# A change to a kernel

A Trainium2 kernel in raw Bass. Each change is traced through the code before it is run; then its result is given, and at the end why.

## The inputs

The reference program's inputs, by name, type and shape:

~~~text
L0_attn_x: float32 [8, 512, 128]
L0_attn_Wq: float32 [128, 128]
L0_attn_bq: float32 [128]
L0_attn_Wk: float32 [128, 128]
L0_attn_bk: float32 [128]
L0_attn_Wv: float32 [128, 128]
L0_attn_bv: float32 [128]
L0_attn_Wo: float32 [128, 128]
L0_attn_bo: float32 [128]
L0_ffn_Wqkv: float32 [6, 128, 3072]
L0_ffn_q_scale: float32 [6, 64]
L0_ffn_k_scale: float32 [6, 64]
L0_ffn_Wo: float32 [6, 1024, 128]
L0_ffn_ln_g: float32 [6, 128]
L0_ffn_ln_b: float32 [6, 128]
L0_ffn_W1: float32 [6, 128, 682]
L0_ffn_b1: float32 [6, 682]
L0_ffn_W2: float32 [6, 341, 128]
L0_ffn_b2: float32 [6, 128]
L1_attn_Wq: float32 [128, 128]
L1_attn_bq: float32 [128]
L1_attn_Wk: float32 [128, 128]
L1_attn_bk: float32 [128]
L1_attn_Wv: float32 [128, 128]
L1_attn_bv: float32 [128]
L1_attn_Wp: float32 [128, 128]
L1_attn_bp: float32 [128]
L1_ffn_W_r: float32 [128, 128]
L1_ffn_W_k: float32 [128, 128]
L1_ffn_W_v: float32 [128, 128]
L1_ffn_mu_r: float32 [128]
L1_ffn_mu_k: float32 [128]
~~~

## The kernel

This version passes the check below. Parts that the changes do not touch are left out, as marked.

~~~python
import math
from contextlib import ExitStack, contextmanager
import numpy as np
import concourse.bass as bass
from concourse import mybir
F32 = mybir.dt.float32
BF16 = mybir.dt.bfloat16
I32 = mybir.dt.int32
ALU = mybir.AluOpType
ACT = mybir.ActivationFunctionType
AX = mybir.AxisListType
D = 128
NB = 8
T = 512
NT = T // 128
LN_EPS = 1e-5
H = 16
HD = D // H
SPLIT = 3
KROWS = SPLIT * SPLIT * HD
ROWS = KROWS + SPLIT
VW = 32
DEPTH = 6
DH = 64
HALF = DH // 2
INNER = H * DH
WIN = 32
NC = 4
CH = H // NC
KC = T + WIN
DI = int(D * 4 * 2 / 3)
FCH = [128, 128, DI - 256]
MASKED = -1e37
QK_SCALE = 8.0
NVEC = 13
RSQRT_MAGIC = float(0x5F3759DF)
BITS_TO_LOG = -0.5 * math.log(2.0) / 2 ** 23
BITS_BIAS = 0.5 * math.log(2.0) * (127.0 - 0.04304)
# ... lines 39 to 42 left out
    def next(self, sem, n=1):
        count = self.used.get(sem.name, (sem, 0))[1] + n
        self.used[sem.name] = (sem, count)
        return count
    def settle(self, eng):
        for sem, count in self.used.values():
# ... lines 49 to 52 left out
def semaphore_set(nc, prefix):
    with ExitStack() as ctx:
        taken = []
        def sem(name):
            taken.append(ctx.enter_context(nc.semaphore(f"{prefix}_{name}")))
            return taken[-1]
        yield sem
        with nc.Block() as block:
            @block.sync
            def _(sp):
                for s in taken:
                    sp.sem_clear(s)
def rsqrt(nc, v, tally, step, a, t, y):
# ... lines 66 to 68 left out
    for i in range(3):
        v.wait_ge(step, tally.next(step))
        nc.vector.scalar_tensor_tensor(out=t, in0=y, scalar=-0.5, in1=y, op0=ALU.mult, op1=ALU.mult).then_inc(step, 1)
        v.wait_ge(step, tally.next(step))
        nc.vector.tensor_tensor(t, t, a, ALU.mult).then_inc(step, 1)
        v.wait_ge(step, tally.next(step))
        last = nc.vector.scalar_tensor_tensor(out=y, in0=t, scalar=1.5, in1=y, op0=ALU.add, op1=ALU.mult)
# ... lines 76 to 100 stand in the diff
            mean(0)
            for b in range(NB):
                if b + 1 < NB:
                    mean(b + 1)
                pe.wait_ge(squared, b + 1)
                for t in range(NT):
                    last = nc.tensor.matmul(var_ps[:, b * NT + t:b * NT + t + 1], sq[:, b % 2, 128 * t:128 * t + 128],
                                            C["inv"][:, 0:1], start=True, stop=True)
                last.then_inc(var_ready, 1)
            pe.wait_ge(rstd_ready, 1)
            for b in range(NB):
                if b >= 2:
                    pe.wait_ge(bc_used, b - 1)
                for t in range(NT):
                    last = nc.tensor.transpose(bc_ps[b % 2][:, 128 * t:128 * t + 128],
                                               rstd[:, b * NT + t:b * NT + t + 1].to_broadcast([128, 128]), C["ident"][:])
                last.then_inc(bc_ready, 1)
        @block.scalar
        def _(act):
            for b in range(NB):
# ... lines 121 to 133 stand in the diff
            rsqrt(nc, v, tally, step, var[:], tmp[:], rstd[:]).then_inc(rstd_ready, 1)
# ... lines 135 to 148 stand in the diff
        bv = sb("bv", [D, D])
        if rope is not None:
            cos, sin, turn = sb("cos", [D, T]), sb("sin", [D, T]), sb("turn", [D, D])
            rs = sb("rs", [D, 2, T])
        xs = sb("xs", [D, T])
        qk = sb("qk", [D, 2, T])
# ... lines 155 to 157 left out
        ks = [sb(f"ks{i}", [ROWS, H, T], BF16) for i in range(2)]
        vt = [sb(f"vt{i}", [D, NT, H, VW]) for i in range(2)]
# ... lines 160 to 163 left out
        pt = [sb(f"pt{i}", [D, 4, T]) for i in range(2)]
        oe = sb("oe", [D, T])
        rsum = sb("rsum", [D, NT, 4])
        ot = sb("ot", [D, NT, D])
# ... lines 168 to 178 stand in the diff
        pair_act = sem("pair_act")
        pair_dve = [sem("pair_dve0"), sem("pair_dve1")]
        qk_ready = sem("qkready")
        turned = sem("turned")
# ... lines 183 to 185 left out
        pool_step, dve_step = sem("pstep"), sem("dstep")
# ... lines 187 to 190 left out
        s_ready = sem("sready")
# ... lines 192 to 199 left out
        oe_ready = sem("oeready")
        otr_ready = sem("otr")
# ... lines 202 to 208 stand in the diff
        SC = HD ** -0.5
        QK_STEP, ROWS_STEP = (4, 9) if rope is None else (5, 8)
        def program(eng, unit):
# ... lines 212 to 217 left out
            unit(0, NB - 1, NB - 2, NB - 3, NB - 4)
            unit(1, None, NB - 1, NB - 2, NB - 3)
            unit(0, None, None, NB - 1, NB - 2)
# ... lines 221 to 236 stand in the diff
                    h = slice(8 * half, 8 * half + 8)
                    for i in range(SPLIT):
                        r = i * SPLIT * HD
# ... lines 240 to 267 left out
                if m is not None and rope is None:
                    load_rows(0, par)
                seen.settle(sp)
# ... lines 271 to 281 stand in the diff
                seen = Tally()
                def split_rows(wait):
                    pool.wait_ge(rows_ready, seen.next(rows_ready))
                    if wait:
                        pool.wait_ge(rparts_free, seen.next(rparts_free))
                    for i in range(SPLIT):
                        last = nc.gpsimd.tensor_copy(rparts[:, i, :], rows[:] if i == 0 else rleft[:])
                        if i < SPLIT - 1:
                            last.then_inc(pool_step, 1)
                            pool.wait_ge(pool_step, seen.next(pool_step))
                            nc.gpsimd.tensor_tensor(rleft[:], rows[:] if i == 0 else rleft[:], rparts[:, i, :],
                                                    ALU.subtract).then_inc(pool_step, 1)
                            pool.wait_ge(pool_step, seen.next(pool_step))
                    last.then_inc(rows_split, 1)
                    pool.drain().then_inc(rows_used, 1)
                if e is not None:
                    split_rows(True)
                if rope is not None and s is not None:
                    pool.wait_ge(qk_ready, seen.next(qk_ready))
                    pool.wait_ge(sin_ready, seen.next(sin_ready))
                    for a in range(2):
                        nc.gpsimd.tensor_tensor(qk[:, a, :], qk[:, a, :], cos[:], ALU.mult).then_inc(pool_step, 1)
                    for a in range(2):
                        pool.wait_ge(pool_step, seen.next(pool_step))
                        last = nc.gpsimd.tensor_tensor(qk[:, a, :], qk[:, a, :], rs[:, a, :], ALU.add)
                    last.then_inc(rotated, 1)
                if m is not None:
                    split_rows(e is not None)
                seen.settle(pool)
            program(pool, unit)
        @block.scalar
        def _(act):
# ... lines 314 to 357 left out
                seen.next(pv_done, before + (H - 2 if e is not None else 0))
                seen.settle(act)
# ... lines 360 to 372 stand in the diff
                def normalise(g):
                    v.wait_ge(otr_ready, seen.next(otr_ready))
                    o = pair[1][:, 0, :].rearrange("p (t r c) -> p t r c", t=NT, r=4)
                    nc.vector.reciprocal(rsum[:], o[:, :, :, HD]).then_inc(dve_step, 1)
# ... lines 377 to 380 left out
                def split(k):
                    i = k // 2
                    src = qk if i == 0 else left
                    if k > 0:
                        v.wait_ge(split_step, seen.next(split_step))
                    if k % 2 == 0:
                        last = nc.vector.tensor_copy(parts[:, i], src[:])
                    else:
                        last = nc.vector.tensor_tensor(left[:], src[:], parts[:, i], ALU.subtract)
                    last.then_inc(qk_split if k == 2 * SPLIT - 2 else split_step, 1)
# ... lines 391 to 431 left out
        def _(pe):
            pe.wait_ge(loaded_pe, 64 if rope is None else 80)
            due = {0: None, 1: None}
            def unit(par, s, m, e, f):
# ... lines 436 to 469 left out
                        last = nc.tensor.transpose(pair[1][:, 0, 128 * t:128 * t + 128], oe[:, 128 * t:128 * t + 128], C["ident"][:])
# ... lines 471 to 479 left out
                for n in range(H):
# ... lines 481 to 532 left out
                            last = nc.tensor.transpose(pair[0][:, 0, 128 * t:128 * t + 128], ot[:, t, :], C["ident"][:])
# ... lines 534 to 542 left out
                    if e is not None:
                        scores(n, 3)
                        if n % 8 == 7:
                            pe.drain().then_inc(qs_used[n // 8], 1)
                seen.next(exp_done, before + (4 * H - 4 if e is not None else 0))
                if m is None:
                    read(0)
# ... lines 550 to 556 stand in the diff
        sem = ctx.enter_context(semaphore_set(nc, "l"))
        wqkv = [sb(f"wqkv{i}", [D, 3 * INNER]) for i in range(2)]
        qkvec = [sb(f"qkvec{i}", [D, 4]) for i in range(2)]
        wo, w1, w2 = sb("wo", [D, INNER // D, D]), sb("w1", [D, 2 * DI]), sb("w2", [D, 3, D])
        vec = sb("vec", [D, NVEC])
        vec_act = sb("vec_act", [D, NVEC])
        tab = sb("tab", [D, 4, T])
        mask = sb("mask", [D, 2, T], BF16)
# ... lines 565 to 571 stand in the diff
        qn, kn = sb("qn", [D, 2, T]), sb("kn", [D, 2, T])
        kbd = [sb(f"kbd{i}", [D, 2, KC]) for i in range(2)]
        norm = sb("norm", [D, NT * 2 * CH + NT])
# ... lines 575 to 577 left out
        seed_bias = sb("seed_bias", [D, 1])
        NSS = NT * 2 * CH
        rnx = sb("rnx", [D, NSS, HALF])
        p = sb("p", [D, NT * CH, 2 * WIN])
        pt = [sb(f"pt{i}", [D, 2, NT * CH, WIN]) for i in range(2)]
        smax = sb("smax", [D, NT * CH])
# ... lines 584 to 602 stand in the diff
                return nc.Fori(first, end, engines=[eng.engine], hint_back_edge=hinted)
            def layer(par, l, last=False):
                body(par, l, "last layer" if last else "layer", 0, NB - 1)
# ... lines 606 to 614 left out
            body(1, None, None, None, NB - 1)
        def live(c, lag, b, prev):
# ... lines 617 to 643 stand in the diff
                        sp.wait_ge(S["pt_ready"], seen.next(S["pt_ready"]))
                        band, turned = pbd[c % 2], pt[c % 2]
# ... lines 646 to 654 stand in the diff
                        sp.wait_ge(S["kn_ready"], seen.next(S["kn_ready"]))
                        for i in range(2):
# ... lines 657 to 665 stand in the diff
        def _(pool):
            def body(par, l, start, b, prev):
# ... lines 668 to 671 left out
                        nc.gpsimd.tensor_tensor(w, y, y, ALU.mult).then_inc(S["pstep"], 1)
                        pool.wait_ge(S["pstep"], seen.next(S["pstep"]))
                        nc.gpsimd.tensor_tensor(w, w, a, ALU.mult).then_inc(S["pstep"], 1)
                        pool.wait_ge(S["pstep"], seen.next(S["pstep"]))
                        nc.gpsimd.tensor_scalar(w, w, -0.5 * k, 1.5 * k, ALU.mult, ALU.add).then_inc(S["pstep"], 1)
# ... lines 677 to 682 left out
                for c in range(NC):
# ... lines 684 to 701 left out
                    if live(c, 2, b, prev):
                        pool.wait_ge(S["rec_ready"], seen.next(S["rec_ready"]))
                        nc.gpsimd.tensor_tensor(p[:], p[:], srec[:].unsqueeze(2).to_broadcast([D, NT * CH, 2 * WIN]),
                                                ALU.mult).then_inc(S["pn_ready"], 1)
                seen.settle(pool)
            layers(pool, body)
        @block.scalar
# ... lines 709 to 715 stand in the diff
                    act.sem_inc(S["late_act"], -16)
                if b is not None:
                    nc.scalar.activation(xc[:], xs[:, b, 0:T], ACT.Copy).then_inc(S["xc_ready"], 1)
                def seeds(lo, hi, wanted, ready):
                    act.wait_ge(wanted, seen.next(wanted))
                    nc.scalar.activation(seed[:, lo:hi], norm[:, lo:hi].bitcast(I32), ACT.Exp, bias=seed_bias[:],
                                         scale=BITS_TO_LOG).then_inc(ready, 1)
                for c in range(NC):
# ... lines 724 to 735 left out
                    if has_var:
                        act.wait_ge(S["centred"], seen.next(S["centred"]))
                        nc.scalar.activation(fsq[:], xcn[:], ACT.Square).then_inc(S["fsq_ready"], 1)
                    if has_ss and c == 3:
                        seeds(0, NSS, S["norm_ready"], S["seed_ready"])
                    if has_var:
# ... lines 742 to 757 stand in the diff
                        act.wait_ge(S["late_act"], 16)
                    if has_var:
                        act.wait_ge(S["xng_ready"], seen.next(S["xng_ready"]))
                        nc.scalar.activation(xnf[:], xng[:], ACT.Identity, bias=vec_act[:, 9:10]).then_inc(S["xnf_ready"], 1)
# ... lines 762 to 768 left out
                    if c == 3 and prev is not None:
                        seen.settle(act)
                        for i, n in enumerate(FCH):
                            act.wait_ge(S["g_ready"], seen.next(S["g_ready"]))
                            nc.scalar.activation(hid[i][0:n, :], R[(2, 3, 0)[i]][0:n, 0, :], ACT.Gelu,
                                                 bias=vec_act[0:n, 10 + i:11 + i]).then_inc(S["gelu_ready"], 1)
                        nc.scalar.preload_act_table_set("exp_and_others")
                seen.settle(act)
# ... lines 777 to 791 stand in the diff
                seen = Tally()
                if start:
                    if prev is not None:
                        v.sem_inc(S["late_dve"], -16)
# ... lines 796 to 801 left out
                def rotate(a):
                    halves_of_pool(1)
                    squared = S["q_dve"] if a == 0 else S["k_dve"]
# ... lines 805 to 812 left out
                    nc.vector.engine_nop().then_inc(S["r0_dve"] if a == 0 else S["r1_dve"], 1)
                def transpose_p(c):
                    if live(c, 3, b, prev):
                        v.wait_ge(S["pt_free"], seen.next(S["pt_free"]))
# ... lines 817 to 822 stand in the diff
                        v.wait_ge(S["late_dve"], 16)
                    has_ss, has_var = live(c, 1, b, prev), c == 3 and prev is not None
# ... lines 825 to 833 left out
                        nc.vector.tensor_tensor(xs[0:64, prev, 0:T], xs[0:64, prev, 0:T], R[2][0:64, 0, :], ALU.add).then_inc(S["step"], 1)
# ... lines 835 to 838 left out
                        nc.vector.tensor_tensor(xcn[:], xs[:, prev, 0:T], R[2][:, 1, :], ALU.subtract).then_inc(S["centred"], 1)
# ... lines 840 to 855 left out
                        nc.vector.tensor_reduce(out=smax[:], in_=sc, op=ALU.max, axis=AX.X).then_inc(S["step"], 1)
# ... lines 857 to 873 left out
                        nc.vector.tensor_reduce(out=ssum[:], in_=p[:], op=ALU.add, axis=AX.X).then_inc(S["step"], 1)
# ... lines 875 to 895 left out
                            v.sem_inc(S["ffn_done"], 1)
                seen.settle(v)
            layers(v, body)
        @block.tensor
# ... lines 900 to 906 stand in the diff
                seen = Tally()
                if start:
                    if prev is not None:
                        pe.sem_inc(S["late_pe"], -48)
# ... lines 911 to 1060 left out
                if b is None:
                    for i in range(4):
# ... lines 1063 to 1151 stand in the diff
        block = ctx.enter_context(nc.Block())
        @block.gpsimd
        def _(pool):
            nc.gpsimd.memset(C["ident"][:], 0.0).then_inc(step, 1)
            nc.gpsimd.memset(C["inv"][:], 1.0 / D)
# ... lines 1157 to 1174 stand in the diff
             "inv": ctx.enter_context(nc.sbuf_tensor("inv", [D, D], F32))}
        make_constants(nc, C)
        x_in = A["x"].rearrange("d (b t) -> d b t", b=NB)
# ... lines 1178 to 1223 stand in the diff
    return np.cos(freqs).astype(np.float32), np.sin(freqs).astype(np.float32)
def layouts(inputs):
    g = {k: np.asarray(v) for k, v in inputs.items()}
# ... lines 1227 to 1235 left out
    cos, sin = rope_tables(T, HD)
    a["cos1"] = np.repeat(np.repeat(cos, 2, axis=1).T, H, axis=0)
    a["sin1"] = np.repeat(np.repeat(sin, 2, axis=1).T, H, axis=0)
    turn = np.zeros((D, D), np.float32)
# ... lines 1240 to 1243 left out
    qk = w[:, :, :2 * INNER].reshape(DEPTH, D, 2, NC, CH, 2, HALF).transpose(0, 1, 2, 3, 5, 4, 6).reshape(DEPTH, D, 2 * INNER)
# ... lines 1245 to 1247 left out
    w2 = np.zeros((DEPTH, 3 * D, D), np.float32)
    w2[:, :DI] = g["L0_ffn_W2"]
    a["w2"] = w2.reshape(DEPTH, 3, D, D).transpose(0, 2, 1, 3)
    vec = np.zeros((DEPTH, D, NVEC), np.float32)
    for i, n in enumerate(("L0_ffn_q_scale", "L0_ffn_k_scale")):
        for half in range(2):
            vec[:, :, 2 * i + half] = np.tile(g[n][:, HALF * half:HALF * half + HALF], (1, CH))
# ... lines 1255 to 1261 left out
    cos, sin = rope_tables(T, DH)
# ... lines 1263 to 1265 left out
    scale = (base[None, :] ** power[:, None]).astype(np.float32)
    inv = (np.float32(1.0) / scale).astype(np.float32)
    a["tab"] = np.stack([np.tile((m * f).T, (CH, 1)) for f in (scale, inv) for m in (cos, sin)], axis=1)
# ... lines 1269 to 1272 left out
    a["mask"] = np.concatenate([np.tile(m, (1, 2)) for m in tiles], axis=1).astype(np.float32) * np.float32(MASKED)
# ... lines 1274 to 1288 left out
~~~

## The check

Each version is built for the chip and then run in the instruction-level simulator with its race detector on. The run must end, and the outputs must be finite and agree with the reference within bounds. A version can fail by a data race, a semaphore race, a deadlock, NaN or inf, wrong values, a read of memory that it has not written, or a refusal by the build. The simulator fills memory that was never written with NaN and refuses most reads of bytes that still belong to an earlier tile. The race detector takes semaphore waits and drains, with what follows from them, as order. Queue order serves between TensorE's matmuls and transposes, except in the row-tile case below; on another engine it does not order a compute instruction's write after an earlier compute instruction's read, whatever the distance. It also counts as data races, when nothing orders them, two engines on one PSUM bank and 32-partition quadrant, reads included; two matmuls from different row tiles of one tiling mode into one bank and quadrant; and two Pool instructions in which different Q7 cores both read or both write the same 16 partitions, the cores being counted from each operand's start partition. A wait on an engine's compute instruction covers its earlier compute instructions. Most reads of SBUF or PSUM bytes last written under another tensor's name are refused, padding included.

## Change 1, to the kernel above

~~~diff
--- before.py
+++ after.py
@@ -76,25 +76,40 @@
         if i < 2:
             last.then_inc(step, 1)
     return last
-def layernorm_pass(nc, name, C, src, dst_parts):
+def layernorm_pass(nc, name, C, sem, src, xc, sq, dst_parts, arrived=None, added=None, loads=None, fills=None):
     with ExitStack() as ctx:
         def sb(n, shape, dt=F32):
             return ctx.enter_context(nc.sbuf_tensor(f"{name}_{n}", shape, dt))
-        sem = ctx.enter_context(semaphore_set(nc, name))
-        xc = sb("xc", [D, NB, T])
-        sq = sb("sq", [D, 2, T])
         var = sb("var", [D, NB * NT])
         tmp = sb("tmp", [D, NB * NT])
         rstd = sb("rstd", [D, NB * NT])
         mean_ps = [ctx.enter_context(nc.psum_tensor(f"{name}_mean{i}", [D, T], F32)) for i in range(2)]
         var_ps = ctx.enter_context(nc.psum_tensor(f"{name}_varp", [D, NB * NT], F32))
         bc_ps = [ctx.enter_context(nc.psum_tensor(f"{name}_bc{i}", [D, T], F32)) for i in range(2)]
-        mean_ready, centred, squared, var_ready = sem("mean"), sem("centred"), sem("squared"), sem("varr")
-        sq_used, rstd_ready, bc_ready, bc_used, step = sem("squsd"), sem("rstd"), sem("bc"), sem("bcused"), sem("step")
+        mean_ready, centred, squared, var_ready = sem("ln_mean"), sem("ln_centred"), sem("ln_squared"), sem("ln_varr")
+        rstd_ready, bc_ready, bc_used, step = sem("ln_rstd"), sem("ln_bc"), sem("ln_bcused"), sem("ln_step")
+        added_ready = sem("ln_added") if added is not None else None
+        filled = sem("ln_filled") if fills is not None else None
         block = ctx.enter_context(nc.Block())
+        if loads is not None:
+            @block.sync
+            def _(sp):
+                loads(sp)
+        if fills is not None:
+            @block.gpsimd
+            def _(pool):
+                done = 0
+                for fill in fills(pool):
+                    fill.then_inc(filled, 1)
+                    done += 1
+                    pool.wait_ge(filled, done)
         @block.tensor
         def _(pe):
             def mean(b):
+                if arrived is not None:
+                    pe.wait_ge(arrived[b], 16)
+                if added is not None:
+                    pe.wait_ge(added_ready, b + 1)
                 if b >= 2:
                     pe.wait_ge(centred, b - 1)
                 nc.tensor.matmul(mean_ps[b % 2][:], C["inv"][:], src[:, b, :], start=True, stop=True).then_inc(mean_ready, 1)
@@ -121,13 +136,21 @@
                 act.wait_ge(centred, b + 1)
                 if b >= 2:
                     act.wait_ge(var_ready, b - 1)
-                nc.scalar.activation(sq[:, b % 2, :], xc[:, b, :], ACT.Square).then_inc(squared, 1)
+                nc.scalar.activation(sq[:, b % 2, :], xc(b), ACT.Square).then_inc(squared, 1)
         @block.vector
         def _(v):
             tally = Tally()
+            def add(b):
+                if added is not None and b < NB:
+                    for part, y in added(b):
+                        last = nc.vector.tensor_tensor(src[part, b, :], src[part, b, :], y, ALU.add)
+                    v.drain().then_inc(added_ready, 1)
+            add(0)
+            add(1)
             for b in range(NB):
+                add(b + 2)
                 v.wait_ge(mean_ready, b + 1)
-                nc.vector.tensor_tensor(xc[:, b, :], src[:, b, :], mean_ps[b % 2][:], ALU.subtract).then_inc(centred, 1)
+                nc.vector.tensor_tensor(xc(b), src[:, b, :], mean_ps[b % 2][:], ALU.subtract).then_inc(centred, 1)
             v.wait_ge(var_ready, NB)
             nc.vector.tensor_scalar(var[:], var_ps[:], LN_EPS, None, ALU.add).then_inc(step, 1)
             v.wait_ge(step, tally.next(step))
@@ -135,14 +158,15 @@
             for b in range(NB):
                 v.wait_ge(bc_ready, b + 1)
                 for part, dst in dst_parts(b):
-                    last = nc.vector.tensor_tensor(dst, xc[part, b, :], bc_ps[b % 2][part, :], ALU.mult)
+                    last = nc.vector.tensor_tensor(dst, xc(b)[part, :], bc_ps[b % 2][part, :], ALU.mult)
                 last.then_inc(bc_used, 1)
-def attention_pass(nc, name, C, x, xn, w, rope):
+def attention_pass(nc, name, C, x, w, rope, x_in=None, added=None):
     wq_d, bqkv_d, wk_d, wv_d, bv_d, wo_d, bo_d = w
     with ExitStack() as ctx:
         def sb(n, shape, dt=F32):
             return ctx.enter_context(nc.sbuf_tensor(f"{name}_{n}", shape, dt))
         sem = ctx.enter_context(semaphore_set(nc, name))
+        xn = sb("xn", [D, NB, T])
         wq, wk, wv, wo = sb("wq", [D, D]), sb("wk", [D, D]), sb("wv", [D, D]), sb("wo", [D, D])
         bqk = sb("bqk", [D, 2])
         bo = sb("bo", [D, 1])
@@ -168,11 +192,32 @@
         of = sb("of", [D, T])
         scratch = [nc.dram_tensor(f"{name}_scr{i}", [2, SPLIT, D, T], BF16).ap() for i in range(2)]
         rscratch = [nc.dram_tensor(f"{name}_rscr{i}", [SPLIT, H // 2, T], BF16).ap() for i in range(2)]
+        loaded_pe, loaded_act, loaded_dve = sem("wpe"), sem("wact"), sem("wdve")
+        loaded_pool = sem("wpool")
+        arrived = None if x_in is None else [sem(f"x{i}") for i in range(4)]
+        def loads(sp):
+            if x_in is not None:
+                for i in range(4):
+                    sp.dma_start(x[:, 2 * i:2 * i + 2, :], x_in[:, 2 * i:2 * i + 2, :]).then_inc(arrived[i], 16)
+            for dst, src in ((wq, wq_d), (wk, wk_d), (wv, wv_d), (wo, wo_d)):
+                sp.dma_start(dst[:], src).then_inc(loaded_pe, 16)
+            sp.dma_start(bqk[:], bqkv_d).then_inc(loaded_act, 16)
+            if rope is not None:
+                sp.dma_start(turn[:], rope[2]).then_inc(loaded_pe, 16)
+                sp.dma_start(sin[:], rope[1]).then_inc(loaded_dve, 16)
+                sp.dma_start(cos[:], rope[0]).then_inc(loaded_pool, 16)
+            sp.dma_start(bo[:], bo_d).then_inc(loaded_dve, 16)
+            sp.dma_start(bv[:], bv_d.partition_broadcast(D)).then_inc(loaded_dve, 16)
+        def fills(pool):
+            for i in range(2):
+                yield nc.gpsimd.memset(ks[i][64:ROWS], 1.0)
+                yield nc.gpsimd.memset(vt[i][:], 0.0)
+                yield nc.gpsimd.memset(vt[i][:, :, :, HD:HD + 1], 1.0)
+        layernorm_pass(nc, f"{name}_ln", C, sem, x, lambda b: xn[:, b, :], qk, lambda b: [(slice(0, D), xn[:, b, :])],
+                       arrived=None if x_in is None else [arrived[b // 2] for b in range(NB)], added=added, loads=loads, fills=fills)
         pair = [ctx.enter_context(nc.psum_tensor(f"{name}_pair{i}", [D, 2, T], F32)) for i in range(2)]
         st = [ctx.enter_context(nc.psum_tensor(f"{name}_st{i}", [D, T], F32)) for i in range(3)]
         op = ctx.enter_context(nc.psum_tensor(f"{name}_o", [D, T], F32))
-        loaded_pe, loaded_act, loaded_dve = sem("wpe"), sem("wact"), sem("wdve")
-        loaded_pool = sem("wpool")
         xs_ready = sem("xs")
         proj_ready = sem("proj")
         v_ready = sem("vps")
@@ -202,7 +247,6 @@
         of_ps = sem("ofps")
         of_ready = sem("ofr")
         wo_ready = sem("wor")
-        ones_ready = sem("ones")
         rows_used = sem("rowsused")
         rparts_free = sem("rpfree")
         block = ctx.enter_context(nc.Block())
@@ -221,16 +265,6 @@
             unit(1, None, None, None, NB - 1)
         @block.sync
         def _(sp):
-            for dst, src in ((wq, wq_d), (wk, wk_d), (wv, wv_d), (wo, wo_d)):
-                sp.dma_start(dst[:], src).then_inc(loaded_pe, 16)
-            sp.dma_start(bqk[:], bqkv_d).then_inc(loaded_act, 16)
-            if rope is not None:
-                sp.dma_start(turn[:], rope[2]).then_inc(loaded_pe, 16)
-                sp.dma_start(sin[:], rope[1]).then_inc(loaded_dve, 16)
-                sp.dma_start(cos[:], rope[0]).then_inc(loaded_pool, 16)
-            sp.dma_start(bo[:], bo_d).then_inc(loaded_dve, 16)
-            sp.dma_start(bv[:], bv_d.partition_broadcast(D)).then_inc(loaded_dve, 16)
-            sp.wait_ge(ones_ready, 2)
             def unit(par, s, m, e, f):
                 seen = Tally()
                 def load_heads(half, p):
@@ -271,11 +305,6 @@
             program(sp, unit)
         @block.gpsimd
         def _(pool):
-            for i in range(2):
-                nc.gpsimd.memset(ks[1 - i][64:ROWS], 1.0).then_inc(pool_step, 1)
-            pool.wait_ge(pool_step, 2)
-            pool.sem_inc(pool_step, -2)
-            pool.sem_inc(ones_ready, 2)
             if rope is not None:
                 pool.wait_ge(loaded_pool, 16)
             def unit(par, s, m, e, f):
@@ -360,13 +389,6 @@
             program(act, unit)
         @block.vector
         def _(v):
-            for i in range(2):
-                nc.vector.memset(vt[i][:], 0.0).then_inc(dve_step, 1)
-            v.wait_ge(dve_step, 2)
-            for i in range(2):
-                nc.vector.memset(vt[i][:, :, :, HD:HD + 1], 1.0).then_inc(dve_step, 1)
-            v.wait_ge(dve_step, 4)
-            v.sem_inc(dve_step, -4)
             v.wait_ge(loaded_dve, 32 if rope is None else 48)
             def unit(par, s, m, e, f):
                 seen = Tally()
@@ -550,7 +572,7 @@
                     read(1)
                 seen.settle(pe)
             program(pe, unit)
-def local_stack(nc, C, xs, A):
+def local_stack(nc, C, xs, x, x_kept, A):
     with ExitStack() as ctx:
         def sb(n, shape, dt=F32):
             return ctx.enter_context(nc.sbuf_tensor(f"l_{n}", shape, dt))
@@ -565,7 +587,7 @@
         ident16 = sb("ident16", [D, D], BF16)
         block4 = sb("block4", [D, CH])
         xc = sb("xc", [D, T])
-        t = [sb(f"t{a}", [D, 4, T]) for a in range(2)]
+        t = [x[:, 4 * a:4 * a + 4, :] for a in range(2)]
         u = [sb(f"u{i}", [D, 4, T]) for i in range(2)]
         sq = [sb(f"sq{a}", [D, 2, T]) for a in range(2)]
         sqs = [sb(f"sqs{a}", [D, T]) for a in range(2)]
@@ -584,19 +606,51 @@
         ssum = sb("ssum", [D, NT * CH])
         srec = sb("srec", [D, NT * CH])
         pbd = [sb(f"pbd{i}", [D, NT + 1, NT * CH * WIN]) for i in range(2)]
-        va = [sb(f"va{c}", [D, NT, CH * DH]) for c in range(NC)]
+        va_all = sb("va", [D, NC, NT, CH * DH])
+        va = [va_all[:, c] for c in range(NC)]
         ot = sb("ot", [D, INNER // D, T])
         xcn, fsq = sb("xcn", [D, T]), sb("fsq", [D, T])
         xng, xnf = fsq, xc
         hid = [fsq, xcn, sb("hid2", [D, T])]
-        R = [ctx.enter_context(nc.psum_tensor(f"l_r{i}", [D, 2, T], F32)) for i in range(4)]
         names = ("late_pe late_act late_dve late_free wqkv_free qkvec_free consts_pe consts_dve xc_ready q_dve q_act k_dve k_act v_act sq_free "
                  "r2_act r0_dve r1_dve r3_dve rq_ready ra_ready sq_sum sq_ready ss_ready norm_read norm_ready seed_ready rn_ready var_ready normv_read normv_ready seedv_ready rnv_ready rnx_ready b_ready r0_dve_b "
-                 "qn_ready kn_ready kbd_full s_ready t_ready p_ready rec_ready pn_ready pt_ready pt_free pbd_free "
+                 "qn_ready kn_ready kbd_full s_ready t_ready p_ready rec_ready pn_ready pt_ready pt_ready_act pt_free pbd_free "
                  "va_ready pv_ready ot_ready wo_ready x_ready mean_ready centred fsq_ready bc_ready xng_ready "
-                 "xnf_ready g_ready a_ready gelu_ready h_ready f_ready ffn_done step pstep init seed_init mask_full").split()
+                 "xnf_ready g_ready a_ready gelu_ready h_ready f_ready ffn_done step pstep kept fetched mask_full").split()
         S = {n: sem(n) for n in names}
         wqkv_full, qkvec_full, pbd_full = ([sem(f"{n}{i}") for i in range(2)] for n in ("wqkv_full", "qkvec_full", "pbd_full"))
+        def load_early(sp, p, l):
+            sp.dma_start(wqkv[p][:], A["wqkv"][l]).then_inc(wqkv_full[p], 16)
+            sp.dma_start(qkvec[p][:], A["vec"][l][:, 0:4]).then_inc(qkvec_full[p], 16)
+        def load_late(sp, l):
+            sp.dma_start(wo[:], A["wo"][l]).then_inc(S["late_pe"], 16)
+            sp.dma_start(w1[:], A["w1"][l]).then_inc(S["late_pe"], 16)
+            sp.dma_start(w2[:], A["w2"][l]).then_inc(S["late_pe"], 16)
+            sp.dma_start(vec[:], A["vec"][l]).then_inc(S["late_dve"], 16)
+            sp.dma_start(vec_act[:], A["vec"][l]).then_inc(S["late_act"], 16)
+        def loads(sp):
+            sp.dma_start(x_kept, x[:]).then_inc(S["kept"], 16)
+            sp.dma_start(p[:].rearrange("p a b -> p (a b)"), A["mask"]).then_inc(S["mask_full"], 16)
+            sp.dma_start(block4[:], A["block4"]).then_inc(S["consts_pe"], 16)
+            sp.dma_start(tab[:], A["tab"]).then_inc(S["consts_dve"], 16)
+            load_early(sp, 0, 0)
+            load_late(sp, 0)
+            sp.wait_ge(S["kept"], 16)
+        def fills(pool):
+            yield nc.gpsimd.memset(xs[64:128, :, 0:1], 0.0)
+            yield nc.gpsimd.memset(seed_bias[:], BITS_BIAS)
+            yield nc.gpsimd.tensor_copy(ident16[:], C["ident"][:])
+            for i in range(2):
+                yield nc.gpsimd.memset(kbd[i][:], 0.0)
+            for i in range(2):
+                yield nc.gpsimd.memset(pbd[i][:], 0.0)
+            pool.wait_ge(S["mask_full"], 16)
+            yield nc.gpsimd.tensor_copy(mask[:], p[:].rearrange("p a b -> p (a b)").rearrange("p (a b) -> p a b", a=2))
+        def skewed(b):
+            return [(slice(0, 64), xs[0:64, b, 0:T]), (slice(64, 128), xs[64:128, b, 1:T + 1])]
+        centred_tokens = va_all[:].rearrange("p c k f -> p (c k f)")
+        layernorm_pass(nc, "b_ln", C, sem, x, lambda b: centred_tokens[:, T * b:T * b + T], sq[0], skewed, loads=loads, fills=fills)
+        R = [ctx.enter_context(nc.psum_tensor(f"l_r{i}", [D, 2, T], F32)) for i in range(4)]
         block = ctx.enter_context(nc.Block())
         def layers(eng, body, hinted=False):
             def loop(first, end):
@@ -617,27 +671,13 @@
             return b is not None if c >= lag else prev is not None
         @block.sync
         def _(sp):
-            sp.dma_start(p[:].rearrange("p a b -> p (a b)"), A["mask"]).then_inc(S["mask_full"], 16)
-            sp.dma_start(block4[:], A["block4"]).then_inc(S["consts_pe"], 16)
-            sp.dma_start(tab[:], A["tab"]).then_inc(S["consts_dve"], 16)
-            def load_early(p, l):
-                sp.dma_start(wqkv[p][:], A["wqkv"][l]).then_inc(wqkv_full[p], 16)
-                sp.dma_start(qkvec[p][:], A["vec"][l][:, 0:4]).then_inc(qkvec_full[p], 16)
-            def load_late(l):
-                sp.dma_start(wo[:], A["wo"][l]).then_inc(S["late_pe"], 16)
-                sp.dma_start(w1[:], A["w1"][l]).then_inc(S["late_pe"], 16)
-                sp.dma_start(w2[:], A["w2"][l]).then_inc(S["late_pe"], 16)
-                sp.dma_start(vec[:], A["vec"][l]).then_inc(S["late_dve"], 16)
-                sp.dma_start(vec_act[:], A["vec"][l]).then_inc(S["late_act"], 16)
-            load_early(0, 0)
-            load_late(0)
             def body(par, l, start, b, prev):
                 seen = Tally()
                 if start == "layer":
                     if prev is not None:
                         sp.wait_ge(S["wqkv_free"], seen.next(S["wqkv_free"]))
                         sp.wait_ge(S["qkvec_free"], seen.next(S["qkvec_free"]))
-                    load_early(1 - par, l + 1)
+                    load_early(sp, 1 - par, l + 1)
                 for c in range(NC):
                     if live(c, 3, b, prev):
                         sp.wait_ge(S["pbd_free"], seen.next(S["pbd_free"]))
@@ -646,9 +686,6 @@
                         for w in range(4):
                             q = slice(32 * w, 32 * w + 32)
                             sp.dma_start(band[q, w, :], turned[q, 1].rearrange("p u i -> p (u i)")).then_inc(pbd_full[c % 2], 16)
-                        for w in range(1, 4):
-                            q, above = slice(32 * w, 32 * w + 32), slice(32 * w - 32, 32 * w)
-                            sp.dma_start(band[above, w, :], turned[q, 0].rearrange("p u i -> p (u i)")).then_inc(pbd_full[c % 2], 16)
                         sp.dma_start(band[96:128, NT, 0:(NT * CH - 2) * WIN],
                                      turned[0:32, 0, 2:, :].rearrange("p u i -> p (u i)")).then_inc(pbd_full[c % 2], 16)
                     if live(c, 1, b, prev):
@@ -657,9 +694,13 @@
                             for r in range(CH):
                                 q = slice(32 * r, 32 * r + 32)
                                 sp.dma_start(kbd[i][q, r % 2, WIN:KC], kn[q, i, :]).then_inc(S["kbd_full"], 16)
+                    if b is None and c == 0:
+                        sp.dma_start(x[:], x_kept).then_inc(S["fetched"], 16)
                 if start and prev is not None:
                     sp.wait_ge(S["late_free"], seen.next(S["late_free"]))
-                    load_late(l)
+                    load_late(sp, l)
+                if b is None:
+                    sp.wait_ge(S["fetched"], seen.next(S["fetched"], 16))
                 seen.settle(sp)
             layers(sp, body)
         @block.gpsimd
@@ -709,7 +750,6 @@
         def _(act):
             act.sem_inc(S["sq_free"], 1)
             nc.scalar.preload_act_table_set("exp_and_others")
-            act.wait_ge(S["seed_init"], 1)
             def body(par, l, start, b, prev):
                 seen = Tally()
                 if start and prev is not None:
@@ -742,16 +782,26 @@
                         seeds(NSS, NSS + NT, S["normv_ready"], S["seedv_ready"])
                     def copy_v():
                         act.wait_ge(S["v_act"], seen.next(S["v_act"]))
-                        nc.scalar.activation(va[c][:], R[2][:].rearrange("p a (k f) -> p (a k) f", k=2), ACT.Copy).then_inc(S["va_ready"], 1)
+                        nc.scalar.activation(va[c], R[2][:].rearrange("p a (k f) -> p (a k) f", k=2), ACT.Copy).then_inc(S["va_ready"], 1)
                         act.drain().then_inc(S["r2_act"], 1)
                     def expand():
                         act.wait_ge(S["rn_ready"], seen.next(S["rn_ready"]))
                         nc.scalar.activation(rnx[:], rn[:, 0:NSS].unsqueeze(2).to_broadcast([D, NSS, HALF]), ACT.Copy)\
                             .then_inc(S["rnx_ready"], 1)
+                    def place_upper_band():
+                        act.wait_ge(S["pt_ready_act"], seen.next(S["pt_ready_act"]))
+                        for w in range(1, 4):
+                            q, above = slice(32 * w, 32 * w + 32), slice(32 * w - 32, 32 * w)
+                            act.dma_start(pbd[c % 2][above, w, :],
+                                          pt[c % 2][q, 0].rearrange("p u i -> p (u i)")).then_inc(pbd_full[c % 2], 16)
+                    if c == 3 and live(c, 3, b, prev):
+                        place_upper_band()
                     if c == 3 and b is not None:
                         copy_v()
                     if has_ss:
                         expand()
+                    if c < 3 and live(c, 3, b, prev):
+                        place_upper_band()
                     if c < 3 and b is not None:
                         copy_v()
                     if c == 3 and b is not None and not start:
@@ -777,15 +827,6 @@
             layers(act, body)
         @block.vector
         def _(v):
-            nc.vector.memset(seed_bias[:], BITS_BIAS).then_inc(S["seed_init"], 1)
-            v.wait_ge(S["mask_full"], 16)
-            nc.vector.tensor_copy(mask[:], p[:].rearrange("p a b -> p (a b)").rearrange("p (a b) -> p a b", a=2))
-            nc.vector.tensor_copy(ident16[:], C["ident"][:])
-            for i in range(2):
-                nc.vector.memset(kbd[i][:], 0.0)
-            for i in range(2):
-                nc.vector.memset(pbd[i][:], 0.0)
-            v.drain().then_inc(S["init"], 1)
             v.wait_ge(S["consts_dve"], 16)
             unread = {"ra": 0}
             def body(par, l, start, b, prev):
@@ -817,6 +858,7 @@
                         v.wait_ge(S["pn_ready"], seen.next(S["pn_ready"]))
                         nc.vector.transpose(pt[c % 2][:].rearrange("p a u i -> p u a i"),
                                             p[:].rearrange("p u (a j) -> p u a j", a=2)).then_inc(S["pt_ready"], 1)
+                        nc.vector.engine_nop().then_inc(S["pt_ready_act"], 1)
                 for c in range(NC):
                     par1 = (c - 1) % 2
                     if c == 3 and b is not None and not start:
@@ -900,7 +942,6 @@
         def _(pe):
             pe.sem_inc(S["pbd_free"], 2)
             pe.sem_inc(S["pt_free"], 2)
-            pe.wait_ge(S["init"], 1)
             pe.wait_ge(S["consts_pe"], 16)
             due = {0: [], 1: [], 2: [], 3: []}
             def body(par, l, start, b, prev):
@@ -1063,89 +1104,103 @@
                         read(i)
                 seen.settle(pe)
             layers(pe, body, hinted=True)
-def gated_mix_pass(nc, C, x, xn, wr_d, wk_d, wv_d, mu_d, out):
+def gated_mix_pass(nc, C, x, wr_d, wk_d, wv_d, mu_d, out):
     with ExitStack() as ctx:
         def sb(n, shape, dt=F32):
             return ctx.enter_context(nc.sbuf_tensor(f"d_{n}", shape, dt))
         sem = ctx.enter_context(semaphore_set(nc, "d"))
+        xn = sb("xn", [D, NB, T + 1])
         wr, wk, wv = sb("wr", [D, D]), sb("wk", [D, D]), sb("wv", [D, D])
         mu, comu = sb("mu", [D, 2]), sb("comu", [D, 2])
+        lsq = sb("lsq", [D, 2, T])
         prev = [[sb(f"prev{p}{a}", [D, T]) for a in range(2)] for p in range(2)]
         mix = [[sb(f"mix{p}{a}", [D, T]) for a in range(2)] for p in range(2)]
         gate = [sb(f"gate{p}", [D, T]) for p in range(2)]
         act_k = [sb(f"act_k{p}", [D, T]) for p in range(2)]
-        res = [sb(f"res{p}", [D, T]) for p in range(2)]
+        res = sb("res", [D, NB, T])
+        w_pe, w_pool = sem("wpe"), sem("wpool")
+        prev_ready, mix_ready, r_ready, k_ready = sem("prev"), sem("mix"), sem("r"), sem("k")
+        gate_ready, act_k_ready, v_ready, gated = sem("gate"), sem("actk"), sem("v"), sem("gated")
+        relu_ready, out_ready, stored = sem("relu"), sem("out"), sem("stored")
+        def loads(sp):
+            sp.dma_start(mu[:], mu_d).then_inc(w_pool, 16)
+            for dst, src in ((wr, wr_d), (wk, wk_d), (wv, wv_d)):
+                sp.dma_start(dst[:], src).then_inc(w_pe, 16)
+        def fills(pool):
+            yield nc.gpsimd.memset(xn[:, :, 0:1], 0.0)
+            pool.wait_ge(w_pool, 16)
+            yield nc.gpsimd.tensor_scalar(comu[:], mu[:], -1.0, 1.0, ALU.mult, ALU.add)
+        layernorm_pass(nc, "d_ln", C, sem, x, lambda b: xn[:, b, 1:T + 1], lsq, lambda b: [(slice(0, D), xn[:, b, 1:T + 1])],
+                       loads=loads, fills=fills)
         r_ps, k_ps, v_ps = ([ctx.enter_context(nc.psum_tensor(f"d_{n}{p}", [D, T], F32)) for p in range(2)] for n in "rkv")
-        w_pe, w_dve, comu_ready = sem("wpe"), sem("wdve"), sem("comu")
-        prev_ready, mix_ready, r_ready, k_ready = sem("prev"), sem("mix"), sem("r"), sem("k")
-        relu_ready, sq_ready, v_ready, out_ready = sem("relu"), sem("sqr"), sem("v"), sem("out")
-        stored, res_free, step = sem("stored"), sem("resfree"), sem("step")
         block = ctx.enter_context(nc.Block())
         @block.sync
         def _(sp):
-            for dst, src in ((wr, wr_d), (wk, wk_d), (wv, wv_d)):
-                sp.dma_start(dst[:], src).then_inc(w_pe, 16)
-            sp.dma_start(mu[:], mu_d).then_inc(w_dve, 16)
-            with sp.Fori(0, NB // 2) as i:
-                for p in range(2):
-                    sp.wait_ge(out_ready, p + 1)
-                    sp.dma_start(out[:, 2 * i + p, :], res[p][:]).then_inc(stored, 16)
-                sp.sem_inc(out_ready, -2)
-                sp.wait_ge(stored, 32)
-                sp.sem_inc(stored, -32)
-                sp.sem_inc(res_free, 1)
+            for b in range(NB):
+                sp.wait_ge(out_ready, b + 1)
+                sp.dma_start(out[:, b, :], res[:, b, :]).then_inc(stored, 16)
+            sp.wait_ge(stored, 16 * NB)
+        @block.gpsimd
+        def _(pool):
+            for b in range(NB):
+                if b >= 2:
+                    pool.wait_ge(mix_ready, b - 1)
+                for a in range(2):
+                    last = nc.gpsimd.tensor_scalar(prev[b % 2][a][:], xn[:, b, 0:T], comu[:, a:a + 1], None, ALU.mult)
+                last.then_inc(prev_ready, 1)
         @block.scalar
         def _(act):
-            act.wait_ge(comu_ready, 1)
-            with act.Fori(0, NB // 2) as i:
-                for p in range(2):
-                    for a in range(2):
-                        last = nc.scalar.activation(prev[p][a][:], xn[:, 2 * i + p, 0:T], ACT.Copy, scale=comu[:, a:a + 1])
-                    last.then_inc(prev_ready, 1)
-                for p in range(2):
-                    act.wait_ge(r_ready, p + 1)
-                    nc.scalar.activation(gate[p][:], r_ps[p][:], ACT.Sigmoid)
-                    act.wait_ge(k_ready, p + 1)
-                    nc.scalar.activation(act_k[p][:], k_ps[p][:], ACT.Relu).then_inc(relu_ready, 1)
-                act.sem_inc(r_ready, -2)
-                act.sem_inc(k_ready, -2)
+            for b in range(NB):
+                act.wait_ge(r_ready, b + 1)
+                if b >= 2:
+                    act.wait_ge(gated, b - 1)
+                nc.scalar.activation(gate[b % 2][:], r_ps[b % 2][:], ACT.Sigmoid).then_inc(gate_ready, 1)
+                act.wait_ge(k_ready, b + 1)
+                if b >= 2:
+                    act.wait_ge(v_ready, b - 1)
+                nc.scalar.activation(act_k[b % 2][:], k_ps[b % 2][:], ACT.Relu).then_inc(relu_ready, 1)
         @block.vector
         def _(v):
-            v.sem_inc(res_free, 1)
-            v.wait_ge(w_dve, 16)
-            nc.vector.tensor_scalar(comu[:], mu[:], -1.0, 1.0, ALU.mult, ALU.add).then_inc(comu_ready, 1)
-            with v.Fori(0, NB // 2) as i:
-                for p in range(2):
-                    v.wait_ge(prev_ready, p + 1)
-                    for a in range(2):
-                        last = nc.vector.scalar_tensor_tensor(out=mix[p][a][:], in0=xn[:, 2 * i + p, 1:T + 1], scalar=mu[:, a:a + 1],
-                                                              in1=prev[p][a][:], op0=ALU.mult, op1=ALU.add)
-                    last.then_inc(mix_ready, 1)
-                for p in range(2):
-                    v.wait_ge(relu_ready, p + 1)
-                    nc.vector.tensor_tensor(act_k[p][:], act_k[p][:], act_k[p][:], ALU.mult).then_inc(sq_ready, 1)
-                v.wait_ge(res_free, 1)
-                for p in range(2):
-                    v.wait_ge(v_ready, p + 1)
-                    nc.vector.tensor_tensor(res[p][:], v_ps[p][:], gate[p][:], ALU.mult).then_inc(step, 1)
-                for p in range(2):
-                    v.wait_ge(step, p + 1)
-                    nc.vector.tensor_tensor(res[p][:], res[p][:], x[:, 2 * i + p, :], ALU.add).then_inc(out_ready, 1)
-                for s, n in ((prev_ready, 2), (relu_ready, 2), (res_free, 1), (v_ready, 2), (step, 2)):
-                    v.sem_inc(s, -n)
+            def mixtures(b):
+                v.wait_ge(prev_ready, b + 1)
+                if b >= 2:
+                    v.wait_ge(k_ready, b - 1)
+                for a in range(2):
+                    last = nc.vector.scalar_tensor_tensor(out=mix[b % 2][a][:], in0=xn[:, b, 1:T + 1], scalar=mu[:, a:a + 1],
+                                                          in1=prev[b % 2][a][:], op0=ALU.mult, op1=ALU.add)
+                last.then_inc(mix_ready, 1)
+            def squared_relu(b):
+                v.wait_ge(relu_ready, b + 1)
+                nc.vector.tensor_tensor(act_k[b % 2][:], act_k[b % 2][:], act_k[b % 2][:], ALU.mult).then_inc(act_k_ready, 1)
+            def result(b):
+                v.wait_ge(gate_ready, b + 1)
+                v.wait_ge(v_ready, b + 1)
+                nc.vector.tensor_tensor(res[:, b, :], v_ps[b % 2][:], gate[b % 2][:], ALU.mult).then_inc(gated, 1)
+                v.wait_ge(gated, b + 1)
+                nc.vector.tensor_tensor(res[:, b, :], res[:, b, :], x[:, b, :], ALU.add).then_inc(out_ready, 1)
+            for b in range(NB + 2):
+                if b < NB:
+                    mixtures(b)
+                if 1 <= b <= NB:
+                    squared_relu(b - 1)
+                if b >= 2:
+                    result(b - 2)
         @block.tensor
         def _(pe):
             pe.wait_ge(w_pe, 48)
-            with pe.Fori(0, NB // 2) as i:
-                for p in range(2):
-                    pe.wait_ge(mix_ready, p + 1)
-                    nc.tensor.matmul(r_ps[p][:], wr[:], mix[p][0][:], start=True, stop=True).then_inc(r_ready, 1)
-                    nc.tensor.matmul(k_ps[p][:], wk[:], mix[p][1][:], start=True, stop=True).then_inc(k_ready, 1)
-                for p in range(2):
-                    pe.wait_ge(sq_ready, p + 1)
-                    nc.tensor.matmul(v_ps[p][:], wv[:], act_k[p][:], start=True, stop=True).then_inc(v_ready, 1)
-                pe.sem_inc(mix_ready, -2)
-                pe.sem_inc(sq_ready, -2)
+            for b in range(NB + 1):
+                if b < NB:
+                    pe.wait_ge(mix_ready, b + 1)
+                    if b >= 2:
+                        pe.wait_ge(gate_ready, b - 1)
+                        pe.wait_ge(relu_ready, b - 1)
+                    nc.tensor.matmul(r_ps[b % 2][:], wr[:], mix[b % 2][0][:], start=True, stop=True).then_inc(r_ready, 1)
+                    nc.tensor.matmul(k_ps[b % 2][:], wk[:], mix[b % 2][1][:], start=True, stop=True).then_inc(k_ready, 1)
+                if b >= 1:
+                    pe.wait_ge(act_k_ready, b)
+                    if b >= 3:
+                        pe.wait_ge(gated, b - 2)
+                    nc.tensor.matmul(v_ps[(b - 1) % 2][:], wv[:], act_k[(b - 1) % 2][:], start=True, stop=True).then_inc(v_ready, 1)
 def make_constants(nc, C):
     with ExitStack() as ctx:
         step = ctx.enter_context(semaphore_set(nc, "const"))("step")
@@ -1157,18 +1212,6 @@
             pool.wait_ge(step, 1)
             nc.gpsimd.affine_select(out=C["ident"][:], in_=C["ident"][:], compare_op=ALU.not_equal, fill=1.0, base=0,
                                     pattern=[[-1, D]], channel_multiplier=1)
-def run_in_block(nc, name, engine, work):
-    with ExitStack() as ctx:
-        done = ctx.enter_context(semaphore_set(nc, name))("done")
-        block = ctx.enter_context(nc.Block())
-        if engine == "sync":
-            @block.sync
-            def _(eng):
-                work(eng, done)
-        else:
-            @block.vector
-            def _(eng):
-                work(eng, done)
 def model(nc, A, out):
     with ExitStack() as ctx:
         C = {"ident": ctx.enter_context(nc.sbuf_tensor("ident", [D, D], F32)),
@@ -1178,46 +1221,14 @@
         x_out = out.rearrange("d (b t) -> d b t", b=NB)
         x_kept = nc.dram_tensor("x_kept", [D, NB, T], F32).ap()
         xs = ctx.enter_context(nc.sbuf_tensor("xs", [D, NB, T + 1], F32))
-        def copy(name, dst, src):
-            def work(sp, done):
-                sp.dma_start(dst, src).then_inc(done, 16)
-                sp.wait_ge(done, 16)
-            run_in_block(nc, name, "sync", work)
-        def skewed(b):
+        x = ctx.enter_context(nc.sbuf_tensor("x", [D, NB, T], F32))
+        def stack_result(b):
             return [(slice(0, 64), xs[0:64, b, 0:T]), (slice(64, 128), xs[64:128, b, 1:T + 1])]
-        def attend(name, x, w, rope):
-            with ExitStack() as c1:
-                xn = c1.enter_context(nc.sbuf_tensor(f"{name}_xn", [D, NB, T], F32))
-                layernorm_pass(nc, f"{name}_ln", C, x, lambda b: [(slice(0, D), xn[:, b, :])])
-                attention_pass(nc, name, C, x, xn, w, rope)
-        with ExitStack() as c1:
-            x = c1.enter_context(nc.sbuf_tensor("x_first", [D, NB, T], F32))
-            copy("load", x[:], x_in)
-            attend("a0", x, [A[k] for k in ("L0_wq", "L0_bqk", "L0_wk", "L0_wv", "L0_bv", "L0_wo", "L0_bo")], None)
-            layernorm_pass(nc, "b_ln", C, x, skewed)
-            copy("keep", x_kept, x[:])
-        def zero_before(v, done):
-            nc.vector.memset(xs[64:128, :, 0:1], 0.0).then_inc(done, 1)
-            v.wait_ge(done, 1)
-        run_in_block(nc, "zero_before", "vector", zero_before)
-        local_stack(nc, C, xs, A)
-        x = ctx.enter_context(nc.sbuf_tensor("x_second", [D, NB, T], F32))
-        copy("fetch", x[:], x_kept)
-        def add_stack(v, done):
-            for b in range(NB):
-                for q, y in skewed(b):
-                    nc.vector.tensor_tensor(x[q, b, :], x[q, b, :], y, ALU.add).then_inc(done, 1)
-            v.wait_ge(done, 2 * NB)
-        run_in_block(nc, "add_stack", "vector", add_stack)
-        attend("a1", x, [A[k] for k in ("L1_wq", "L1_bqk", "L1_wk", "L1_wv", "L1_bv", "L1_wo", "L1_bo")],
-               (A["cos1"], A["sin1"], A["turn1"]))
-        xn = ctx.enter_context(nc.sbuf_tensor("d_xn", [D, NB, T + 1], F32))
-        def zero_first(v, done):
-            nc.vector.memset(xn[:, :, 0:1], 0.0).then_inc(done, 1)
-            v.wait_ge(done, 1)
-        run_in_block(nc, "zero_first", "vector", zero_first)
-        layernorm_pass(nc, "d_ln", C, x, lambda b: [(slice(0, D), xn[:, b, 1:T + 1])])
-        gated_mix_pass(nc, C, x, xn, A["d_wr"], A["d_wk"], A["d_wv"], A["d_mu"], x_out)
+        attention_pass(nc, "a0", C, x, [A[k] for k in ("L0_wq", "L0_bqk", "L0_wk", "L0_wv", "L0_bv", "L0_wo", "L0_bo")], None, x_in=x_in)
+        local_stack(nc, C, xs, x, x_kept, A)
+        attention_pass(nc, "a1", C, x, [A[k] for k in ("L1_wq", "L1_bqk", "L1_wk", "L1_wv", "L1_bv", "L1_wo", "L1_bo")],
+                       (A["cos1"], A["sin1"], A["turn1"]), added=stack_result)
+        gated_mix_pass(nc, C, x, A["d_wr"], A["d_wk"], A["d_wv"], A["d_mu"], x_out)
 def rope_tables(n, width):
     inv = np.float32(1.0) / np.float32(10000.0) ** (np.arange(0, width, 2, dtype=np.float32) / np.float32(width))
     freqs = np.arange(n, dtype=np.float32)[:, None] * inv[None, :].astype(np.float32)
~~~

### Trace

1. The hunks in order.
- `layernorm_pass`: takes `sem`, `xc(b)` and `sq` from the caller; new `arrived`, `added_ready`, `filled`; Sync runs `loads`, Pool runs `fills`.
- `attention_pass`: owns `xn`; weight loads and the `ks`/`vt` fills move into its layernorm; `ones_ready` and the DVE memsets go.
- `local_stack`: `t` becomes slices of `x`; `va_all`; layernorm inside; `R` allocated after it; `x` saved and fetched; three band DMAs move to the Act queue under `pt_ready_act`; `init` and `seed_init` go.
- `gated_mix_pass`: unrolled over 8 items, `prev` made on Pool, `res` widened to [D, NB, T].
- `model`: one `x`; the copy and add blocks go.

2. Does `arrived` cover the DVE reads of `x`? PE waits `arrived[b // 2]` at 16 before `mean(b)`; DVE reads `src[:, b, :]` after `wait_ge(mean_ready, b + 1)`, incremented by that matmul. One DMA per semaphore, so 16 means landed. Covered.

3. In-place `xc(b)` = `xn[:, b, :]`: ACT reads it for Square, PE consumes `sq`, and DVE waits `var_ready` at 8 before any final multiply. So all ACT reads precede the overwrites. `sq` is `qk` or `sq[0]`, both [D,2,T]; slot b%2 is rewritten at b=2 after `var_ready` 1. For `b_ln`, `centred_tokens` has 4·4·256 = 4096 = 8·512 columns, which fits. Inputs of the skewed halves both start at partition 0 or both at 64, so the quadrants match.

4. `added`: `add(0)`, `add(1)`, then at b=0 `add(2)`, then `mean_ready` 1. PE's `mean(0)` needs `added_ready` 1, already given. At b=6 `add(8)` does nothing; the eight increments meet `mean(7)`. The drain precedes each increment, and DVE's own re-read of `x` follows `mean_ready`, which follows `added_ready`. No cycle and no stale read.

5. Fills: each is followed by `pool.wait_ge(filled, done)`, so `vt` zero then one is ordered, and all land before the block ends. What did the removed waits cover? `ones_ready`: `ks` ones, now in the earlier block. `init`: `mask`, `ident16`, `kbd`, `pbd`, all in fills. `seed_init`: `seed_bias`, in fills. `p` holds the mask until the Pool copy after `mask_full` 16. The memset of `xs[64:128, :, 0:1]` and DVE's writes to columns 1..T are disjoint. Nothing uses PSUM on Pool.

6. PSUM: layernorm takes 2+1+2 = 5 banks, released before `pair`, `R` or the six gated banks are entered. SBUF: local tensors printed come to about 188 KB with `xs` and `x`, well below 208 KiB; `t` no longer adds 16 KiB. Attention holds `xn`, `x` and `xs` as before, plus only 384 bytes of layernorm tensors.

7. `x` as scratch. The store `x_kept <- x` is waited by `kept` 16 before the layernorm block ends, so later `t` writes follow it. The fetch is issued in the body with `b is None` at c=0. Can `t` still be in use? That body has no new sequence, so no new rotation is expected; the last products belong to the previous sequence's chunk 3. Just before the fetch, `live(0, 1)` is true and Sync waits `S["kn_ready"]` for that chunk, whose normalised k comes downstream of the rotation. The lines that read `t` are left out; the printed order puts the fetch behind the chain. The end waits `fetched` 16 before settling.

8. Act's band DMAs. V emits transpose, then `engine_nop().then_inc(S["pt_ready_act"], 1)`; a wait on the nop covers the earlier transpose. Conditions: `live(c, 3, b, prev)` on both sides: first body, only c=3; last body, c=0..2. Counts agree. `pbd_full` still gets 4+3+1 = 8 DMAs, 128 per chunk, so no constant moves. Destinations `above` and `q` are disjoint rows at each w.

9. Is the band free when Act writes it? Sync waits `pbd_free`; Act does not. Its chain is `pt_ready_act` <- transpose <- `v.wait_ge(S["pt_free"], ...)`. With two buffers, transpose c needs the third `pt_free`, which comes from PE for chunk c-2. Whether that increment sits after the chunk's PV matmuls, or whether Act or V has by then waited on their result, is in lines left out. If it sits right after the `pbd_full` wait, a DMA could overtake the matmul reads. PE owns both counters, each starting at 2, and a chunk's PV output has to be evacuated by another engine an iteration before the buffer's reuse, which would order it. Open, but not shown as a fault.

10. Does Act's new wait close a cycle? V's transpose needs `pn_ready` from Pool, of work exponentiated in an earlier Act iteration, and `pt_free`, which needs an earlier chunk's DMAs, already issued by Act. At c=3 the placing comes before `copy_v`; at c<3 after `expand`, whose `rn_ready` does not depend on the placing of this chunk in the printed lines. No cycle is visible.

11. Gated pass, run by hand. b=0: Pool makes `prev[0]`, V mixes, PE does r and k. b=1: the same in slot 1, then PE's v for item 0 waits `act_k_ready` 1, given by `squared_relu(0)`. b=2: Pool waits `mix_ready` 1; V waits `k_ready` 1, so `mix[0]` was read by both matmuls; PE waits `gate_ready` 1 and `relu_ready` 1 before reusing `r_ps[0]`, `k_ps[0]`; ACT waits `gated` 1 for `gate[0]` and `v_ready` 1 for `act_k[0]`. V's `result(0)` at b=2 needs v of item 0, issued at PE b=1 with no wait on V beyond `squared_relu(0)`. b=3: v of item 2 overwrites `v_ps[0]` after `gated` 1. Last: PE b=8 waits `act_k_ready` 8, `gated` 6; V b=8 squares item 7, then result 6, and b=9 gives result 7. ACT for item 2's gate needs `result(0)`, before which V does only `mixtures(2)` and `squared_relu(1)`. No cycle. `res` has a slot per item; `stored` is read only at 128, the full total.

12. Operands: Pool `tensor_scalar` with a [P,1] `comu` is in SBUF, and `comu` was waited in fills; `xn` column 0 is zeroed there. `mu` is read by V in the next block after Pool waited `w_pool`. The layernorm's semaphore names carry the `ln_` prefix.

13. Weighing: the layernorm, gated and residual paths close on printed waits. The riskiest new access is Act's DMA into `pbd` without `pbd_free`, held through `v.wait_ge(S["pt_free"], ...)` as far as printed; second is the early fetch into `x`, held by `kn_ready`. No certain fault was found, so a pass is forecast, with a data race on `pbd` as the main alternative.

Verdict before the run: it passes the check (chance of passing: 69 in 100).

### Result

The version passed the check.

## Why change 1 passed

A near version failed with a data race:

~~~text
RaceCondition: Serialization hazard (Pool instruction with Q7 core 4 writing SBUF partitions 64-79 then Pool instruction with Q7 core 0 writing SBUF partitions 64-79): the earlier instruction is Pool instruction #11 and engine Pool is only synchronized with Pool instructions through #8 when the current instruction issues; two Q7 cores both reading, or both writing, the same 16 SBUF partitions at the same time can corrupt data and hang the Pool engine (seen on trn2 hardware). Make the Pool engine wait for the earlier instruction's completion before it issues the current one.
Earlier instruction:
[cut]
~~~

From that version to this one (the hunks that bear on the fault; 2 others are left out):

~~~diff
--- before.py
+++ after.py
@@ -99,7 +99,9 @@
             @block.gpsimd
             def _(pool):
-                fills(pool)
-                pool.drain().then_inc(filled, 1)
-                pool.wait_ge(filled, 1)
+                done = 0
+                for fill in fills(pool):
+                    fill.then_inc(filled, 1)
+                    done += 1
+                    pool.wait_ge(filled, done)
         @block.tensor
         def _(pe):
@@ -209,8 +211,7 @@
         def fills(pool):
             for i in range(2):
-                nc.gpsimd.memset(vt[i][:, :, :, 0:HD], 0.0)
-                nc.gpsimd.memset(vt[i][:, :, :, HD + 1:], 0.0)
-                nc.gpsimd.memset(vt[i][:, :, :, HD:HD + 1], 1.0)
-                nc.gpsimd.memset(ks[i][64:ROWS], 1.0)
+                yield nc.gpsimd.memset(ks[i][64:ROWS], 1.0)
+                yield nc.gpsimd.memset(vt[i][:], 0.0)
+                yield nc.gpsimd.memset(vt[i][:, :, :, HD:HD + 1], 1.0)
         layernorm_pass(nc, f"{name}_ln", C, sem, x, lambda b: xn[:, b, :], qk, lambda b: [(slice(0, D), xn[:, b, :])],
                        arrived=None if x_in is None else [arrived[b // 2] for b in range(NB)], added=added, loads=loads, fills=fills)
~~~

The riskiest place is the sequence of Pool fills in `attention_pass`. `ks[i][64:ROWS]` covers partitions 64 to 74, while `vt[i][:]` starts at 0. By the check's stated rule, cores are counted from each operand's start partition. So core 4 fills partitions 64-79 of `vt`, and core 0 serves those partitions for `ks`.

The tensors are different, so no data dependence orders them. What orders them is `pool.wait_ge(filled, done)` after every yielded fill.

The near version ran `vt`, `vt`, `vt`, `ks` with one `pool.drain().then_inc(filled, 1)` after them all. Its message has core 4, then core 0, both writing 64-79, with Pool synchronised only through #8. The pair is cut; likely #11 is the third `vt` memset of the first trip and the later instruction is the `ks` memset. The Trainium skill agrees that consecutive Pool instructions are no barrier between Q7 cores.

Before change 1 the two sets of memsets were on different engines: Pool filled only `ks`, Vector filled `vt`.

On a chip. No chip run of this version is shown, and a pass in the simulator leaves that open.

The trace in hindsight. The forecast was right. Step 5 decided it, by quoting `pool.wait_ge(filled, done)`, but it used the wait only for "`vt` zero then one" and for the fills landing before the block ends; it never tested cores of operands starting at 0 and at 64, so the real risk closed without being named.

Step 6 is false: "local tensors printed come to about 188 KB with `xs` and `x`". The printed tensors with the two constants total 201,140 bytes, about 196.4 KiB, against roughly 208 KiB, before tensors in left-out lines. Step 3's list for `sq` is incomplete: the gated pass hands over `lsq`, also [D, 2, T], which changes nothing in its argument.

Steps 7, 9 and 10 rested partly on left-out lines. The pass settles, for the simulator, the `pbd` reuse doubt of steps 9 and 13, the early fetch into `x`, and the possible cycle.

To carry over. When fills move onto Pool, compare the start partitions of its instructions, even on unrelated tensors: where different cores write the same 16 partitions, look for a completion wait or an explicit drain between the two, since one drain at the end does not separate them.
